# A change to a kernel

A Trainium2 kernel in raw Bass. Each change is traced through the code before it is run; then its result is given, and at the end why.

## The inputs

From the reference program:

~~~python
kernel_name = 'mk_seq_postln_d1_jaxref_r4_790da4'
~~~

The reference program's inputs, by name, type and shape:

~~~text
L0_attn_x: float32 [2, 2048, 256]
L0_attn_norm_w: float32 [256]
L0_attn_norm_b: float32 [256]
L0_attn_in_proj_w: float32 [1024, 256]
L0_attn_conv_w: float32 [512, 1, 4]
L0_attn_conv_b: float32 [512]
L0_attn_x_proj_w: float32 [33, 512]
L0_attn_dt_w: float32 [512, 1]
L0_attn_dt_b: float32 [512]
L0_attn_A_log: float32 [512, 16]
L0_attn_D_skip: float32 [512]
L0_attn_out_proj_w: float32 [256, 512]
L0_ffn_router_w: float32 [256, 8]
L0_ffn_router_b: float32 [8]
L0_ffn_w1: float32 [8, 256, 1024]
L0_ffn_b1: float32 [8, 1024]
L0_ffn_w2: float32 [8, 1024, 256]
L0_ffn_b2: float32 [8, 256]
~~~

## The kernel

This version passes the check below. Parts that the changes do not touch are left out, as marked.

~~~python
from contextlib import ExitStack
import concourse.bass as bass
from concourse import mybir
F32 = mybir.dt.float32
BF16 = mybir.dt.bfloat16
U32 = mybir.dt.uint32
ALU = mybir.AluOpType
ACT = mybir.ActivationFunctionType
P = 128
DIM = 256
DI = 512
DG = DI // P
KD = DIM // P
NST = 16
TAPS = 4
BATCH, SEQ = 2, 2048
TOK = BATCH * SEQ
NT = TOK // P
SEC = 512
QT = SEC // P
NB = NST // QT
STEPS = NB * DG
TPB = SEQ // P
XR = 12
EXPERTS, HID, CAP = 8, 1024, 640
SLOTS = EXPERTS * CAP
ST = CAP // P
HG = HID // P
HALF = CAP // 2
ROW = DIM + 2
EPS = 1e-5
FAR = 1.0e6
LEAD = QT + 2
BACK = LEAD + QT
FULL = -(-(BACK + 2) // QT) * QT
RT = 10
LAG = 5
FT = 4
# ... lines 39 to 41 left out
ACC0 = 4
# ... lines 43 to 46 left out
def number(tile):
    return tile.section * QT + tile.within if isinstance(tile, Tile) else tile
def past(n):
    return number(n) + 1
class Tile:
    def __init__(self, section, within):
        self.section = section + within // QT if within // QT else section
        self.within = within % QT
    def __add__(self, n):
        return Tile(self.section, self.within + n)
    def __sub__(self, n):
        return Tile(self.section, self.within - n)
    def __rmul__(self, n):
        return self.section * (QT * n) + self.within * n
    def __floordiv__(self, n):
        return self.section if n == QT else self.section // (n // QT)
    def __mod__(self, n):
        return self.within if n == QT else (QT * self.section + self.within) % n
def build(nc, x, norm_w, norm_b, in_w, conv_w, conv_b, xp_w, dt_w, dt_b, a_log, d_skip, out_w,
          router_w, router_b, w1, b1, w2, b2, out):
    with ExitStack() as ctx:
        scope = [ctx]
        def sb(name, shape, dt=F32):
            return scope[0].enter_context(nc.sbuf_tensor(name, shape, dt))
        def sem(name):
            return ctx.enter_context(nc.semaphore(name))
        b_rows = nc.dram_tensor("b_rows", [NT // QT, NST, SEC], F32, kind="Internal").ap()
        slot_rows = nc.dram_tensor("slot_rows", [SLOTS, ROW], F32, kind="Internal").ap()
        y_rows = nc.dram_tensor("y_rows", [TOK, DIM], F32, kind="Internal").ap()
        banks = ctx.enter_context(nc.psum_tensor("banks", [P, 8, 512], F32))
        hT_ps = [banks[:, 2, :], banks[:, 3, :]]
        front_a, front_b = banks[:, 4, :], banks[:, 5, :]
        back_a, back_b = banks[:, 6, :], banks[:, 7, :]
        ident = sb("ident", [P, P])
# ... lines 81 to 90 left out
        out_sb = sb("out_sb", [P, DG, DIM])
# ... lines 92 to 104 left out
        skip_diag = sb("skip_diag", [P, DG, P])
# ... lines 106 to 135 left out
        acc = sb("acc", [P, 2, QT, DI])
        acc_tile = sb("acc_tile", [P, DI])
        y_tile = sb("y_tile", [P, DG, P])
# ... lines 139 to 225 left out
        acc_done = sem("acc_done")
        acct_done = sem("acct_done")
        acc_zeroed = sem("acc_zeroed")
        yT_psum = sem("yT_psum")
        y_done = sem("y_done")
        o_psum = sem("o_psum")
        r_done = sem("r_done")
# ... lines 233 to 254 left out
        pos_done = sem("pos_done")
# ... lines 256 to 282 left out
        def apart(eng):
            eng.nop(nofuse=True)
        SPANS = {"A": (0, NT),
# ... lines 286 to 293 left out
        def phases(names):
            ends = sorted({n for s in names for n in SPANS[s]} | {LEAD - 1, FULL, NT})
            return [(a, b, QT if a == FULL else 1, [s for s in names if SPANS[s][0] <= a and b <= SPANS[s][1]])
                    for a, b in zip(ends, ends[1:])]
        def tile_number(i, per, within):
            return i if per == 1 else Tile(i, within)
        def tcol(t):
            return bass.ds((t % QT) * P, P)
# ... lines 302 to 304 left out
            def load_expert(e, k):
                sp.dma_start(w1_sb[k][:, :, :], w1[e].rearrange("(k p) n -> p k n", p=P)).then_inc(w1_in[k], 16)
                sp.dma_start(w2_sb[k][:, :, :], w2[e].rearrange("(g p) n -> p g n", p=P)).then_inc(w2_in[k], 16)
# ... lines 308 to 377 left out
        def _(pool):
# ... lines 379 to 383 left out
            pool.iota(token_no[:, :], pattern=[[P, NT]], base=0, channel_multiplier=1,
                      allow_small_or_imprecise_dtypes=True).then_inc(masks_made, 1)
            pool.wait_ge(masks_made, 5)
            pool.affine_select(out=ident[:, :], in_=ident[:, :], compare_op=ALU.not_equal, fill=1.0, base=0,
# ... lines 388 to 400 left out
            pool.memset(taken[:, :], 0.0).then_inc(state_zeroed, 1)
            pool.memset(acc[:, :, :, :], 0.0).then_inc(state_zeroed, 1)
            pool.wait_ge(masks_made, 8)
            pool.wait_ge(empty_made, 2)
# ... lines 405 to 407 left out
            def make_u(c, k):
                j, g = k // DG, k % DG
                if k == 0:
                    pool.wait_ge(dx_done, past(QT * (c // QT) + QT))
                    pool.wait_ge(b_loaded, 16 * (c + 1) + 16)
                pool.wait_ge(scans_done, STEPS * c + k - 3 + SCAN0)
                apart(pool)
                pool.tensor_tensor(u[:, k % 4, :], dx[:, (c // QT) % 2, g, :], b_bc[:, c % 2, j, :],
                                   ALU.mult).then_inc(u_ready, 1)
            def make_delta(f, c, scanning):
                pool.wait_ge(sprelu_done, past(f + 1))
                pool.wait_ge(spln_done, number(f + 1))
                if scanning:
                    pool.wait_ge(scans_done, STEPS * QT * (c // QT) + SCAN0)
                apart(pool)
                pool.tensor_tensor(delta[:, (f // QT) % 2, :, tcol(f)], sp_ln[:, :, :], sp_relu[:, :, :],
                                   ALU.add).then_inc(delta_done, 1)
            def make_dx(f):
                pool.wait_ge(delta_done, past(f + 1))
                pool.wait_ge(xc_done, past(f + 1))
                apart(pool)
                pool.tensor_tensor(dx[:, (f // QT) % 2, :, tcol(f)], delta[:, (f // QT) % 2, :, tcol(f)],
                                   xc[:, f % RT, :, :], ALU.mult).then_inc(dx_done, 1)
            def number_rows(q):
                pool.wait_ge(scattered, 32 * q + 16)
                apart(pool)
                pool.tensor_copy(rows[:, :, DIM + 1], token_no[:, bass.ds(number(q), 1)].to_broadcast([P, 2]))\
                    .then_inc(ids_done, 1)
# ... lines 436 to 465 left out
            def add_rows(e, k):
# ... lines 467 to 470 left out
                for t in range(ST):
                    pool.wait_ge(eow_done, past(ST * e + t + 1))
                    apart(pool)
                    pool.indirect_dma_start(
                        y_rows[:, :], bass.IndirectOffsetOnAxis(ap=gidx[:, k, t:t + 1], axis=0), eo_w[:, k, t, :],
                        None, bounds_check=TOK - 1, oob_is_err=False, compute_op=ALU.add).then_inc(added, 16)
            with pool.Fori(0, EXPERTS // 2) as pair:
                e = 2 * pair
                for k in range(2):
                    add_rows(e + k, k)
            for s in range(NT // FT):
                now = slice(s * FT, (s + 1) * FT)
                pool.wait_ge(fmv_done, FT * (s + 1))
                pool.tensor_scalar(fveps[:, now], fmv[:, now, 1], EPS, None, ALU.add).then_inc(fveps_done, 1)
                pool.wait_ge(fveps_done, s + 1)
                pool.tensor_tensor(frstd[:, now], fveps[:, now], mhalf[:, :], ALU.pow).then_inc(frstd_done, 1)
        @block.scalar
        def _(act):
# ... lines 489 to 503 left out
            act.wait_ge(state_zeroed, 11)
            def decay(c, k):
                j, g = k // DG, k % DG
                if k == 0:
                    act.wait_ge(delta_done, past(QT * (c // QT) + QT))
                act.wait_ge(scans_done, STEPS * c + k - 3 + SCAN0)
                apart(act)
                act.activation(decays[k % 4], delta[:, (c // QT) % 2, g, :], ACT.Exp,
                               scale=nega[:, bass.ds((c % QT) * NB + j, 1), g]).then_inc(decay_ready, 1)
            def clear_acc(p):
                act.wait_ge(acct_done, number(p + 1))
                act.activation(acc[:, (p // QT) % 2, p % QT, :], zero[:, 0:1].to_broadcast([P, DI]), ACT.Copy)\
                    .then_inc(acc_zeroed, 1)
            def front_inverse_std(t):
                act.wait_ge(mv1_done, number(t + 1))
                apart(act)
                act.activation(veps[:, 0:1], mv[:, 1:2], ACT.Ln, bias=eps[:, 0:1]).then_inc(veps1_done, 1)
                act.wait_ge(veps1_done, number(t + 1))
                act.activation(rstd[:, 0:1], veps[:, 0:1], ACT.Exp, scale=-0.5).then_inc(rstd1_done, 1)
            def back_inverse_std(p):
                act.wait_ge(mv2_done, number(p + 1))
                apart(act)
                act.activation(veps2[:, :], mv2[:, 1:2], ACT.Ln, bias=eps[:, 0:1]).then_inc(veps2_done, 1)
                act.wait_ge(veps2_done, number(p + 1))
                act.activation(rstd2[:, :], veps2[:, :], ACT.Exp, scale=-0.5).then_inc(rstd2_done, 1)
            def take_xnT(t):
                act.wait_ge(xnT_psum, past(t + 1))
                act.wait_ge(z_psum, past(t))
                for k in range(KD):
                    act.activation(xnT[:, k, :], front_a[:, k * P:(k + 1) * P], ACT.Identity,
                                   bias=nb_sb[:, k:k + 1], scale=nw_sb[:, k:k + 1]).then_inc(xnT_done, 1)
            def take_xi(t):
                act.wait_ge(xi_psum, number(t + 1))
                act.wait_ge(conv_psum, past(t))
                act.wait_ge(xi_done, past(2 * t))
                apart(act)
                act.activation(xi[:, :, 0:TAPS - 1], halo[:, t // TPB, :, :], ACT.Copy).then_inc(halo_in, 1)
                ps = front_b.rearrange("p (g t) -> p g t", g=DG)
                act.activation(xi[:, :, TAPS - 1:], ps, ACT.Copy).then_inc(xi_done, 1)
                act.wait_ge(halo_in, number(t + 1))
                apart(act)
                act.activation(halo[:, t // TPB, :, :], ps[:, :, P - TAPS + 1:P], ACT.Copy).then_inc(xi_done, 1)
            def take_z_xc(b, back, q):
                act.preload_act_table_set("silu_and_others")
                act.wait_ge(z_psum, past(b + 1))
                if back:
                    act.wait_ge(y_done, past(q + 1))
                act.activation(sz[:, b % RT, :, :], front_a.rearrange("p (g t) -> p g t", g=DG),
                               ACT.Silu).then_inc(sz_done, 1)
                act.wait_ge(conv_psum, past(b + 1))
                act.wait_ge(xc_done, past(b))
                for g in range(DG):
                    act.activation(xc_tile[:, g, :], front_b[:, g * P:(g + 1) * P], ACT.Silu,
                                   bias=cb_sb[:, g:g + 1]).then_inc(xct_done, 1)
                act.preload_act_table_set("natural_log_exp_and_others")
            def keep_xc(b, back, q):
                act.wait_ge(xct_done, DG * (b + 1))
                if back:
                    act.wait_ge(yT_psum, past(q + 1))
                act.activation(xc[:, b % RT, :, :], xc_tile[:, :, :], ACT.Copy).then_inc(xc_done, 1)
            def take_xp(t, bank):
                act.wait_ge(xp_psum, number(t + 1))
                act.wait_ge(b_stored, 16 * t + 16)
                act.activation(bt_tile[:, :], bank[0:1 + NST, 0:P], ACT.Copy).then_inc(xp_done, 1)
                act.wait_ge(dt_psum, past(t))
                act.activation(xp0[0:1, :], bank[0:1, 0:P], ACT.Copy).then_inc(xp_done, 1)
                act.activation(c_sb[:, (t // QT) % 3, t % QT, :], bank[:, P:P + NST], ACT.Copy)\
                    .then_inc(xp_done, 1)
            def softplus_part(b, n, bank):
                v = bank.rearrange("p (g t) -> p g t", g=DG)
                if n == 0:
                    act.wait_ge(dt_psum, past(b + 1))
                    act.wait_ge(delta_done, past(b))
                    act.activation(sp_ln[:, :, :], v, ACT.Abs).then_inc(spabs_done, 1)
                if n == 1:
                    act.activation(sp_relu[:, :, :], v, ACT.Relu).then_inc(sprelu_done, 1)
                if n == 2:
                    act.wait_ge(spabs_done, number(b + 1))
                    act.activation(sp_ln[:, :, :], sp_ln[:, :, :], ACT.Exp, scale=-1.0).then_inc(spexp_done, 1)
                if n == 3:
                    act.wait_ge(spexp_done, number(b + 1))
                    act.activation(sp_ln[:, :, :], sp_ln[:, :, :], ACT.Ln, bias=1.0).then_inc(spln_done, 1)
            def fill_rows(q):
                act.wait_ge(x1_done, past(q + 1))
                act.wait_ge(scattered, 32 * q + 16)
                act.activation(rows[:, :, 0:DIM],
                               x1_tile[:, :].rearrange("p (a d) -> p a d", a=1).to_broadcast([P, 2, DIM]), ACT.Copy)\
                    .then_inc(x1_copied, 1)
            def take_x1T(q):
                act.wait_ge(x1T_psum, past(q + 1))
                act.activation(x1T[:, :, :].rearrange("p k t -> p (k t)"), back_a[:, 0:KD * P], ACT.Copy)\
                    .then_inc(x1T_done, 1)
            def gate_exps(p):
                act.wait_ge(negmax_done, number(p + 1))
                act.wait_ge(gate_done, past(p))
                act.activation(gexp[:, :], logits[:, :], ACT.Exp, bias=negmax[:, 0:1], accum_out=gden[:, 0:1])\
                    .then_inc(gexp_done, 1)
                act.activation(gtop[:, :], top8[:, 0:2], ACT.Exp, bias=negmax[:, 0:1]).then_inc(gexp_done, 1)
            def fill(t, second, last):
                take_xnT(t)
                if second:
                    keep_xc(t - 1, False, t)
                    take_xp(t - 1, back_b)
                take_xi(t)
                front_inverse_std(t + 1)
                if second:
                    for n in range(4):
                        softplus_part(t - 1, n, back_a)
                if not last:
                    take_z_xc(t, False, t)
            act.preload_act_table_set("natural_log_exp_and_others")
            act.wait_ge(state_zeroed, 11)
            front_inverse_std(0)
            for first, last, per, stages in phases("ABCDR"):
                with act.Fori(first // per, last // per) as loop:
                    for within in range(per):
                        i = tile_number(loop, per, within)
                        t, c, p, q = i, i - LEAD, i - BACK, i - BACK - 1
                        if "C" not in stages and "A" in stages:
                            fill(t, "B" in stages, last == LEAD)
                            continue
                        for k in range(STEPS):
                            if "C" in stages:
                                decay(c, k)
                            if "R" in stages and k == 2:
                                back_inverse_std(q)
                            if "B" in stages and k == 3:
                                take_z_xc(t - 1, "R" in stages, q)
                            if "B" in stages and k == 4:
                                keep_xc(t - 1, "R" in stages, q)
                            if "R" in stages and k == 4:
                                take_x1T(q)
                            if "R" in stages and k == 5:
                                fill_rows(q)
                            if "A" in stages and k == 6:
                                take_xnT(t)
                            if "R" in stages and k == 9:
                                gate_exps(q)
                            if "A" in stages and k == 9:
                                take_xi(t)
                            if "B" in stages and k == 10:
                                if "C" in stages:
                                    act.wait_ge(acc_done, QT * NST * (c // QT) + ACC0)
                                take_xp(t - 1, front_a)
                            if "D" in stages and k == 11:
                                clear_acc(p)
# ... lines 650 to 656 left out
            def gelu(e, k):
                act.wait_ge(down_psum, past(ST * e))
                for m in range(HG):
                    act.wait_ge(up_psum, HG * e + m + 1)
                    pair = banks[:, 2 * (m % 2):2 * (m % 2) + 2, 0:HALF]
                    act.activation(hid[:, m, :].rearrange("p (a b) -> p a b", a=2), pair, ACT.Gelu,
                                   bias=b1_sb[:, e, m:m + 1]).then_inc(gelu_done, 1)
# ... lines 664 to 674 left out
        @block.tensor
        def _(pe):
            pe.wait_ge(masks_made, 8)
            def state_sums(c, k):
                j, tt = k // DG, k % DG
                if tt == 0:
                    pe.wait_ge(scans_done, STEPS * c + DG * (j + 1) + SCAN0)
                pe.wait_ge(acc_done, STEPS * c + k - 1 + ACC0)
                if k in (0, 5, 6, 7, 8, 12, 13, 14, 15):
                    for n in range(1):
                        pe.matmul(hT_ps[k % 2][:, 0:P], ident[:, :], ident[:, :], start=True, stop=True)
                for g in range(DG):
                    mm = pe.transpose(hT_ps[k % 2][:, g * P:(g + 1) * P], h[:, j % 2, g, tt * P:(tt + 1) * P],
                                      ident[:, :])
                mm.then_inc(hT_psum, 1)
            def x_norm_T(t):
                pe.wait_ge(xn_done, number(t + 1))
                pe.wait_ge(sz_done, past(t))
                for k in range(KD):
                    mm = pe.transpose(front_a[:, k * P:(k + 1) * P], xn[:, k * P:(k + 1) * P], ident[:, :])
                mm.then_inc(xnT_psum, 1)
            def project_in(half, bank, m):
                for k in range(KD):
                    mm = pe.matmul(bank[:, m * P:(m + 1) * P],
                                   in_sb[:, k, half * DI + m * P:half * DI + (m + 1) * P], xnT[:, k, :],
                                   start=(k == 0), stop=(k == KD - 1))
                return mm
            def convolve(g):
                for j in range(TAPS):
                    mm = pe.matmul(front_b[:, g * P:(g + 1) * P], conv_diag[:, g, j, :], xi[:, g, j:j + P],
                                   start=(j == 0), stop=(j == TAPS - 1))
                return mm
            def project_x(b, bank):
                pe.wait_ge(xct_done, DG * (b + 1))
                for g in range(DG):
                    pe.matmul(bank[0:1 + NST, 0:P], xp_sb[:, g, 0:1 + NST], xc_tile[:, g, :],
                              start=(g == 0), stop=(g == DG - 1))
                for g in range(DG):
                    mm = pe.matmul(bank[:, P:P + NST], xc_tile[:, g, :], xp_sb[:, g, 1 + NST:],
                                   start=(g == 0), stop=(g == DG - 1))
                mm.then_inc(xp_psum, 1)
            def project_dt(t, bank):
                pe.wait_ge(xp_done, past(3 * (t + 1)))
                for g in range(DG):
                    mm = pe.matmul(bank[:, g * P:(g + 1) * P], dt_sb[:, g * P:(g + 1) * P], xp0[:, :],
                                   start=True, stop=True)
                mm.then_inc(dt_psum, 1)
            def y_channels(p, g0, g1):
                for g in range(g0, g1):
                    pe.matmul(back_a[:, g * P:(g + 1) * P], acc_tile[:, g * P:(g + 1) * P], ident[:, :],
                              start=True, stop=False)
                    mm = pe.matmul(back_a[:, g * P:(g + 1) * P], skip_diag[:, g, :],
                                   xc[:, p % RT, g, :], start=False, stop=True)
                return mm
            def project_out(p, g0, g1):
                for g in range(g0, g1):
                    mm = pe.matmul(back_b[:, 0:DIM], y_tile[:, g, :], out_sb[:, g, :],
                                   start=(g == 0), stop=(g == DG - 1))
                return mm
            def x1_T(p):
                pe.wait_ge(x1_done, past(p + 1))
                for k in range(KD):
                    mm = pe.transpose(back_a[:, k * P:(k + 1) * P], x1_tile[:, k * P:(k + 1) * P], ident[:, :])
                mm.then_inc(x1T_psum, 1)
            def route(p):
                pe.wait_ge(x1T_done, past(p + 1))
                pe.wait_ge(r_done, past(p + 1))
                for k in range(KD):
                    mm = pe.matmul(back_b[:, 0:EXPERTS], x1T[:, k, :], rw_sb[:, k, :],
                                   start=(k == 0), stop=(k == KD - 1))
                mm.then_inc(lg_psum, 1)
            def count(p):
                pe.wait_ge(mask_done, number(p + 1))
                pe.matmul(back_b[:, 0:EXPERTS], upper_b[:, :], mask_b[:, :], start=True, stop=True)
                pe.matmul(back_b[:, EXPERTS:2 * EXPERTS], ones_b[:, :], mask_b[:, :], start=True, stop=True)\
                    .then_inc(cnt_psum, 1)
            def fill(t, second):
                b = t - 1
                x_norm_T(t)
                if second:
                    project_x(b, back_b)
                pe.wait_ge(xnT_done, KD * (t + 1))
                if second:
                    pe.wait_ge(xct_done, DG * t)
                else:
                    pe.wait_ge(in_proj_in, 16)
                for m in range(DG):
                    mm = project_in(0, front_b, m)
                mm.then_inc(xi_psum, 1)
                if second:
                    pe.wait_ge(sprelu_done, past(b))
                    project_dt(b, back_a)
                for m in range(DG):
                    mm = project_in(1, front_a, m)
                mm.then_inc(z_psum, 1)
                pe.wait_ge(xi_done, past(2 * (t + 1)))
                if not second:
                    pe.wait_ge(weights_in, 16 * 3)
                    pe.wait_ge(small_in, 16 * 10)
                    pe.wait_ge(consts_made, 2 + DG * TAPS + DG)
                    pe.wait_ge(state_zeroed, 11)
                for g in range(DG):
                    mm = convolve(g)
                mm.then_inc(conv_psum, 1)
            for first, last, per, stages in phases("ABCDR"):
                with pe.Fori(first // per, last // per) as loop:
                    for within in range(per):
                        i = tile_number(loop, per, within)
                        t, b, c, p, q = i, i - 1, i - LEAD, i - BACK, i - BACK - 1
                        if "C" not in stages and "A" in stages:
                            fill(t, "B" in stages)
                            continue
                        for k in range(STEPS):
                            if "C" in stages:
                                state_sums(c, k)
                            if "A" in stages and k == 0:
                                x_norm_T(t)
                            if "R" in stages and k == 0:
                                route(q)
                            if "A" in stages and k == 1:
                                pe.wait_ge(xnT_done, KD * (t + 1))
                                pe.wait_ge(xct_done, DG * t)
                                project_in(0, front_b, 0)
                                project_in(0, front_b, 1)
                            if "A" in stages and k == 2:
                                project_in(0, front_b, 2)
                                project_in(0, front_b, 3).then_inc(xi_psum, 1)
                            if "D" in stages and k == 3:
                                pe.wait_ge(acct_done, number(p + 1))
                                pe.wait_ge(x1T_done, past(p))
                                y_channels(p, 0, 2)
                            if "D" in stages and k == 3:
                                y_channels(p, 2, DG).then_inc(yT_psum, 1)
                            if "R" in stages and k == 5:
                                count(q)
                            if "B" in stages and k == 4:
                                if "A" in stages:
                                    pe.wait_ge(xnT_done, KD * (t + 1))
                                project_x(b, front_a)
                            if "B" in stages and k == 6:
                                if "A" in stages:
                                    pe.wait_ge(xi_done, past(2 * (t + 1)))
                                project_dt(b, front_b)
                            if "D" in stages and k == 7:
                                pe.wait_ge(y_done, past(p + 1))
                                pe.wait_ge(pos_done, past(2 * p))
                                project_out(p, 0, 2)
                            if "D" in stages and k == 8:
                                project_out(p, 2, DG).then_inc(o_psum, 1)
                            if "A" in stages and k == 9:
                                pe.wait_ge(xi_done, past(2 * (t + 1)))
                                pe.wait_ge(sprelu_done, past(b + 1))
                                convolve(0)
                            if "A" in stages and k == 9:
                                convolve(1)
                            if "A" in stages and k == 10:
                                convolve(2)
                            if "A" in stages and k == 10:
# ... lines 833 to 840 left out
                            if "A" in stages and k == 12:
                                project_in(1, front_a, 3).then_inc(z_psum, 1)
                            if "D" in stages and k == 13:
                                x1_T(p)
            def gathered_T(e, k, kd):
                if kd == 0:
                    pe.wait_ge(xg_in[k], 8 * (e - k) + 16)
                pe.wait_ge(xgT_done, past(KD * e + kd))
                for t in range(ST):
                    mm = pe.transpose(banks[:, 6:8, :].rearrange("p a b -> p (a b)")[:, t * P:(t + 1) * P],
                                      xg[:, k, t, kd * P:(kd + 1) * P], ident[:, :])
                mm.then_inc(xgT_psum, 1)
# ... lines 853 to 883 left out
        def _(dve):
            def scan_step(c, k):
                j, g = k // DG, k % DG
                if g == 0:
                    dve.wait_ge(carry_saved, NB * c + j - 1 + CARRY0)
                dve.wait_ge(decay_ready, STEPS * c + k + 1)
                dve.wait_ge(u_ready, STEPS * c + k + 1 + U0)
                if g == 0:
                    dve.wait_ge(hT_psum, DG * (NB * c + j) - 4 + HT0)
                dve.tensor_tensor_scan(h[:, j % 2, g, :], decays[k % 4], u[:, k % 4, :],
                                       carry[:, c // TPB, bass.ds((c % QT) * NB + j, 1), g],
                                       ALU.mult, ALU.add).then_inc(scans_done, 1)
            def save_carry(c, j):
                dve.wait_ge(scans_done, STEPS * c + DG * (j + 1) + SCAN0)
                apart(dve)
                dve.tensor_copy(carry[:, c // TPB, bass.ds((c % QT) * NB + j, 1), :]
                                .rearrange("p a g -> p (a g)"), h[:, j % 2, :, SEC - 1])\
                    .then_inc(carry_saved, 1)
            def add_state(c, k):
                j, tt = k // DG, k % DG
                n = STEPS * c + k
                if k == 0:
                    dve.wait_ge(acc_zeroed, QT * (c // QT) - QT + ACCZ0)
                    dve.wait_ge(xp_done, past(3 * QT * (c // QT) + 3 * QT))
                dve.wait_ge(hT_psum, n + 1 + HT0)
                dve.wait_ge(acc_done, n - 3 + ACC0)
                a = acc[:, (c // QT) % 2, tt, :]
                dve.scalar_tensor_tensor(out=a, in0=hT_ps[tt % 2],
                                         scalar=c_sb[:, (c // QT) % 3, tt, bass.ds((c % QT) * NB + j, 1)],
                                         in1=a, op0=ALU.mult, op1=ALU.add).then_inc(acc_done, 1)
            def take_acc(p):
                dve.wait_ge(acc_done, QT * NST * (p // QT) + QT * NST + ACC0)
                dve.wait_ge(yT_psum, past(p))
                apart(dve)
                dve.tensor_copy(acc_tile[:, :], acc[:, (p // QT) % 2, p % QT, :]).then_inc(acct_done, 1)
            def front_stats(t):
                dve.wait_ge(x_loaded, 16 * (t + 1))
                dve.bn_stats(stat[:, :], x_ring[:, t % XR, :]).then_inc(st1_done, 1)
            def front_mean(t):
                dve.wait_ge(st1_done, number(t + 1))
                apart(dve)
                dve.bn_aggr(mv[:, :], stat[:, :]).then_inc(mv1_done, 1)
            def front_norm(t):
                dve.wait_ge(rstd1_done, number(t + 1))
                dve.wait_ge(xnT_psum, past(t))
                dve.tensor_scalar(xn[:, :], x_ring[:, t % XR, :], mv[:, 0:1], rstd[:, 0:1],
                                  ALU.subtract, ALU.mult).then_inc(xn_done, 1)
            def gate_y(p):
                dve.wait_ge(yT_psum, past(p + 1))
                dve.wait_ge(o_psum, past(p))
                dve.tensor_tensor(y_tile[:, :, :], back_a.rearrange("p (g t) -> p g t", g=DG),
                                  sz[:, p % RT, :, :], ALU.mult).then_inc(y_done, 1)
            def residual(p):
                dve.wait_ge(o_psum, past(p + 1))
                dve.wait_ge(x1_done, past(p))
                dve.scalar_tensor_tensor(out=r_tile[:, :], in0=x_ring[:, p % XR, :], scalar=2.0,
                                         in1=back_b[:, 0:DIM], op0=ALU.mult, op1=ALU.add)\
                    .then_inc(r_done, 1)
            def residual_stats(p):
                dve.wait_ge(r_done, past(p + 1))
                dve.bn_stats(stat2[:, :], r_tile[:, :]).then_inc(st2_done, 1)
            def residual_mean(p):
                dve.wait_ge(st2_done, number(p + 1))
                apart(dve)
                dve.bn_aggr(mv2[:, :], stat2[:, :]).then_inc(mv2_done, 1)
            def norm_x1(p):
                dve.wait_ge(rstd2_done, number(p + 1))
                dve.wait_ge(y_stored, 16 * p + 16)
                dve.wait_ge(x1_copied, past(p))
                dve.wait_ge(x1T_psum, past(p))
                dve.tensor_scalar(x1_tile[:, :], r_tile[:, :], mv2[:, 0:1], rstd2[:, 0:1],
                                  ALU.subtract, ALU.mult).then_inc(x1_done, 1)
            def choose(q, part):
                if part == 0:
                    dve.wait_ge(lg_psum, number(q + 1))
                    dve.wait_ge(gexp_done, past(2 * q))
                    dve.tensor_tensor(logits[:, :], back_b[:, 0:EXPERTS], rb_sb[:, :], ALU.add)\
                        .then_inc(lg_done, 1)
                if part == 1:
                    dve.wait_ge(lg_done, past(q + 1))
                    apart(dve)
                    dve.max(top8[:, :], logits[:, :]).then_inc(top_done, 1)
                if part == 2:
                    dve.wait_ge(top_done, number(q + 1))
                    apart(dve)
                    dve.max_index(idx8[:, :], top8[:, :], logits[:, :]).then_inc(idx_done, 1)
                    dve.tensor_scalar(negmax[:, :], top8[:, 0:1], -1.0, None, ALU.mult).then_inc(negmax_done, 1)
                if part == 3:
                    dve.wait_ge(idx_done, number(q + 1))
                    dve.tensor_copy(idxf[:, :], idx8[:, 0:2]).then_inc(idxf_done, 1)
                if part == 4:
                    dve.wait_ge(idxf_done, number(q + 1))
                    for k in range(2):
                        dve.tensor_scalar(choice[:, k, :], iota8[:, :], idxf[:, k:k + 1], None, ALU.is_equal)\
                            .then_inc(choice_done, 1)
                if part == 5:
                    dve.wait_ge(choice_done, 2 * (q + 1))
                    dve.wait_ge(cnt_psum, past(q))
                    dve.tensor_tensor(mask_b[:, :], choice[:, 0, :], choice[:, 1, :], ALU.add)\
                        .then_inc(mask_done, 1)
            def gate_weights(q, part):
                if part == 0:
                    dve.wait_ge(gexp_done, past(2 * q + 2))
                    dve.reciprocal(grec[:, :], gden[:, :]).then_inc(grec_done, 1)
                if part == 1:
                    dve.wait_ge(grec_done, number(q + 1))
                    dve.wait_ge(scattered, 32 * q + 16)
                    dve.tensor_scalar(rows[:, :, DIM], gtop[:, :], grec[:, 0:1], None, ALU.mult)\
                        .then_inc(gate_done, 1)
            def place(q, part):
                if part == 0:
                    dve.wait_ge(cnt_psum, past(q + 1))
                    dve.wait_ge(taken_done, past(q))
                    dve.tensor_tensor(pos[:, :], back_b[:, 0:EXPERTS], taken[:, :], ALU.add)\
                        .then_inc(pos_done, 1)
                if part == 1:
                    dve.wait_ge(pos_done, past(2 * q + 1))
                    dve.tensor_tensor(taken[:, :], back_b[:, EXPERTS:2 * EXPERTS], taken[:, :], ALU.add)\
                        .then_inc(pos_done, 1)
                if part == 2:
                    dve.wait_ge(pos_done, past(2 * q + 2))
                    dve.tensor_tensor(pick[:, :, :], choice[:, :, :],
                                      pos[:, :].rearrange("p (a e) -> p a e", a=1).to_broadcast([P, 2, EXPERTS]),
                                      ALU.mult).then_inc(taken_done, 1)
                if part == 3:
                    dve.wait_ge(taken_done, past(q + 1))
                    dve.tensor_reduce(posk[:, :], pick[:, :, :], mybir.AxisListType.X, ALU.add)\
                        .then_inc(pick_done, 1)
                if part == 4:
                    dve.wait_ge(pick_done, number(q + 1))
                    dve.scalar_tensor_tensor(out=slotf[:, :], in0=idxf[:, :], scalar=float(CAP), in1=posk[:, :],
                                             op0=ALU.mult, op1=ALU.add).then_inc(slotf_done, 1)
                    dve.tensor_scalar(over[:, :], posk[:, :], float(CAP), FAR, ALU.is_ge, ALU.mult)\
                        .then_inc(over_done, 1)
                if part == 5:
                    dve.wait_ge(slotf_done, number(q + 1))
                    dve.wait_ge(over_done, number(q + 1))
                    dve.wait_ge(scattered, 32 * q + 16)
                    dve.tensor_tensor(slot[:, :], slotf[:, :], over[:, :], ALU.add).then_inc(slot_done, 1)
            dve.memset(empty_row[:, 0:ROW - 1], 0.0).then_inc(empty_made, 1)
            dve.memset(empty_row[:, ROW - 1:ROW], FAR).then_inc(empty_made, 1)
# ... lines 1025 to 1029 left out
            dve.tensor_copy(upper_b[:, :], upper[:, :]).then_inc(consts_made, 1)
            for g in range(DG):
                for j in range(TAPS):
                    dve.tensor_scalar(conv_diag[:, g, j, :], ident[:, :], cw_sb[:, g, j:j + 1], None, ALU.mult)\
                        .then_inc(consts_made, 1)
            for g in range(DG):
                dve.tensor_scalar(skip_diag[:, g, :], ident[:, :], ds_sb[:, g:g + 1], None, ALU.mult)\
                    .then_inc(consts_made, 1)
            dve.wait_ge(state_zeroed, 11)
            for first, last, per, stages in phases("ACEDR"):
                with dve.Fori(first // per, last // per) as loop:
                    for within in range(per):
                        i = tile_number(loop, per, within)
                        t, c, p, q = i, i - LEAD, i - BACK, i - BACK - 1
                        for k in range(STEPS):
                            if "C" in stages:
                                scan_step(c, k)
                            if "R" in stages and k == 1:
                                norm_x1(q)
                            if "A" in stages and k == 1:
                                front_norm(t)
                            if "D" in stages and k == 5:
                                take_acc(p)
                            if "R" in stages and k in (6, 7, 8):
                                choose(q, 2 * (k - 6))
                            if "D" in stages and k == 9:
                                gate_y(p)
                            if "R" in stages and k in (10, 11, 12):
                                place(q, 2 * (k - 10))
                            if "A" in stages and k == 11:
                                front_stats(t + 1)
                            if "D" in stages and k == 14:
                                residual_stats(p)
                            if "E" in stages and k < LAG:
                                add_state(c - 1, k + STEPS - LAG)
                            if "C" in stages and k >= LAG:
# ... lines 1066 to 1072 left out
                            if "R" in stages and k == 9:
                                gate_weights(q, 0)
                            if "R" in stages and k in (10, 11, 12):
                                place(q, 2 * (k - 10) + 1)
                            if "R" in stages and k == 10:
                                gate_weights(q, 1)
                            if "A" in stages and k == 11:
                                front_mean(t + 1)
                            if "D" in stages and k == 13:
                                residual(p)
                            if "D" in stages and k == 14:
                                residual_mean(p)
            def take_gathered(e, k):
                dve.wait_ge(xg_in[k], 8 * (e - k) + 16)
                dve.wait_ge(landed, past(e))
                dve.tensor_copy(gidx[:, k, :], xg[:, k, :, ROW - 1]).then_inc(gidx_done, 1)
                for kd in range(KD):
                    dve.wait_ge(xgT_psum, KD * e + kd + 1)
                    dve.tensor_copy(xgT[:, k, kd, :],
                                    banks[:, 6:8, :].rearrange("p a b -> p (a b)")[:, 0:CAP])\
                        .then_inc(xgT_done, 1)
            def weigh(e, k, following):
# ... lines 1095 to 1098 left out
                for t in range(ST):
                    dve.wait_ge(down_psum, past(ST * e + t + 1))
                    dve.tensor_tensor(eo[:, t, :], banks[:, 4 + (ST * k + t) % 2, 0:DIM], b2_bc[:, e, :],
                                      ALU.add).then_inc(eob_done, 1)
                    dve.wait_ge(eob_done, ST * e + t + 1 + EOB0)
                    dve.tensor_scalar(eo_w[:, k, t, :], eo[:, t, :], xg[:, k, t, DIM:DIM + 1], None, ALU.mult)\
# ... lines 1105 to 1113 left out
            def minus_mean_rstd(s):
                now = slice(s * FT, (s + 1) * FT)
                dve.wait_ge(frstd_done, s + 1)
                dve.scalar_tensor_tensor(out=nmr[:, now], in0=fmv[:, now, 0], scalar=-1.0, in1=frstd[:, now],
                                         op0=ALU.mult, op1=ALU.mult).then_inc(fnmr_done, 1)
            for s in range(NT // FT):
                dve.wait_ge(yt_in[s], 16)
# ... lines 1121 to 1128 left out
_INS = ["x", "norm_w", "norm_b", "in_proj_w", "conv_w", "conv_b", "x_proj_w", "dt_w", "dt_b", "A_log", "D_skip",
        "out_proj_w", "router_w", "router_b", "w1", "b1", "w2", "b2"]
def kernel(**inputs):
# ... lines 1132 to 1137 left out
    for name in _INS:
        part = "L0_ffn_" if name in ("router_w", "router_b", "w1", "b1", "w2", "b2") else "L0_attn_"
# ... lines 1140 to 1152 left out
        args.append(nc.dram_tensor(f"in_{name}_dram", a.shape, _mybir.dt.from_np(a.dtype), kind="ExternalInput").ap())
    out = nc.dram_tensor("out_0_dram", (TOK, DIM), F32, kind="ExternalOutput").ap()
# ... lines 1155 to 1158 left out
~~~

## The check

Each version is built for the chip and then run in the instruction-level simulator with its race detector on. The run must end, and the outputs must be finite and agree with the reference within bounds. A version can fail by a data race, a semaphore race, a deadlock, NaN or inf, wrong values, a read of memory that it has not written, or a refusal by the build. The simulator fills memory that was never written with NaN and refuses most reads of bytes that still belong to an earlier tile.

## Change 1, to the kernel above

~~~diff
--- before.py
+++ after.py
@@ -510,8 +510,14 @@
                 apart(act)
                 act.activation(decays[k % 4], delta[:, (c // QT) % 2, g, :], ACT.Exp,
                                scale=nega[:, bass.ds((c % QT) * NB + j, 1), g]).then_inc(decay_ready, 1)
+            def take_acc(p):
+                act.wait_ge(acc_done, QT * NST * (p // QT) + QT * NST + ACC0)
+                act.wait_ge(yT_psum, past(p))
+                apart(act)
+                act.activation(acc_tile[:, :], acc[:, (p // QT) % 2, p % QT, :], ACT.Copy).then_inc(acct_done, 1)
             def clear_acc(p):
                 act.wait_ge(acct_done, number(p + 1))
+                apart(act)
                 act.activation(acc[:, (p // QT) % 2, p % QT, :], zero[:, 0:1].to_broadcast([P, DI]), ACT.Copy)\
                     .then_inc(acc_zeroed, 1)
             def front_inverse_std(t):
@@ -611,6 +617,15 @@
                         softplus_part(t - 1, n, back_a)
                 if not last:
                     take_z_xc(t, False, t)
+            def drain(p, q, stages):
+                if "R" in stages:
+                    back_inverse_std(q)
+                if "D" in stages:
+                    take_acc(p)
+                if "R" in stages:
+                    take_x1T(q)
+                    fill_rows(q)
+                    gate_exps(q)
             act.preload_act_table_set("natural_log_exp_and_others")
             act.wait_ge(state_zeroed, 11)
             front_inverse_std(0)
@@ -619,8 +634,11 @@
                     for within in range(per):
                         i = tile_number(loop, per, within)
                         t, c, p, q = i, i - LEAD, i - BACK, i - BACK - 1
-                        if "C" not in stages and "A" in stages:
-                            fill(t, "B" in stages, last == LEAD)
+                        if "C" not in stages:
+                            if "A" in stages:
+                                fill(t, "B" in stages, last == LEAD)
+                            else:
+                                drain(p, q, stages)
                             continue
                         for k in range(STEPS):
                             if "C" in stages:
@@ -637,6 +655,8 @@
                                 fill_rows(q)
                             if "A" in stages and k == 6:
                                 take_xnT(t)
+                            if "D" in stages and k == 7:
+                                take_acc(p)
                             if "R" in stages and k == 9:
                                 gate_exps(q)
                             if "A" in stages and k == 9:
@@ -681,8 +701,7 @@
                     pe.wait_ge(scans_done, STEPS * c + DG * (j + 1) + SCAN0)
                 pe.wait_ge(acc_done, STEPS * c + k - 1 + ACC0)
                 if k in (0, 5, 6, 7, 8, 12, 13, 14, 15):
-                    for n in range(1):
-                        pe.matmul(hT_ps[k % 2][:, 0:P], ident[:, :], ident[:, :], start=True, stop=True)
+                    pe.matmul(hT_ps[k % 2][:, 0:P], ident[:, :], ident[:, :], start=True, stop=True)
                 for g in range(DG):
                     mm = pe.transpose(hT_ps[k % 2][:, g * P:(g + 1) * P], h[:, j % 2, g, tt * P:(tt + 1) * P],
                                       ident[:, :])
@@ -719,16 +738,16 @@
                     mm = pe.matmul(bank[:, g * P:(g + 1) * P], dt_sb[:, g * P:(g + 1) * P], xp0[:, :],
                                    start=True, stop=True)
                 mm.then_inc(dt_psum, 1)
-            def y_channels(p, g0, g1):
+            def y_channels(p, g0, g1, bank):
                 for g in range(g0, g1):
-                    pe.matmul(back_a[:, g * P:(g + 1) * P], acc_tile[:, g * P:(g + 1) * P], ident[:, :],
+                    pe.matmul(bank[:, g * P:(g + 1) * P], acc_tile[:, g * P:(g + 1) * P], ident[:, :],
                               start=True, stop=False)
-                    mm = pe.matmul(back_a[:, g * P:(g + 1) * P], skip_diag[:, g, :],
+                    mm = pe.matmul(bank[:, g * P:(g + 1) * P], skip_diag[:, g, :],
                                    xc[:, p % RT, g, :], start=False, stop=True)
                 return mm
-            def project_out(p, g0, g1):
+            def project_out(p, g0, g1, bank):
                 for g in range(g0, g1):
-                    mm = pe.matmul(back_b[:, 0:DIM], y_tile[:, g, :], out_sb[:, g, :],
+                    mm = pe.matmul(bank[:, 0:DIM], y_tile[:, g, :], out_sb[:, g, :],
                                    start=(g == 0), stop=(g == DG - 1))
                 return mm
             def x1_T(p):
@@ -776,13 +795,32 @@
                 for g in range(DG):
                     mm = convolve(g)
                 mm.then_inc(conv_psum, 1)
+            def drain(p, q, stages):
+                if "D" in stages:
+                    pe.wait_ge(acct_done, number(p + 1))
+                    pe.wait_ge(y_done, past(p))
+                    y_channels(p, 0, DG, front_a).then_inc(yT_psum, 1)
+                if "R" in stages:
+                    pe.wait_ge(pos_done, past(2 * q))
+                    route(q)
+                if "D" in stages:
+                    pe.wait_ge(y_done, past(p + 1))
+                    pe.wait_ge(r_done, past(p))
+                    project_out(p, 0, DG, front_b).then_inc(o_psum, 1)
+                if "R" in stages:
+                    count(q)
+                if "D" in stages:
+                    x1_T(p)
             for first, last, per, stages in phases("ABCDR"):
                 with pe.Fori(first // per, last // per) as loop:
                     for within in range(per):
                         i = tile_number(loop, per, within)
                         t, b, c, p, q = i, i - 1, i - LEAD, i - BACK, i - BACK - 1
-                        if "C" not in stages and "A" in stages:
-                            fill(t, "B" in stages)
+                        if "C" not in stages:
+                            if "A" in stages:
+                                fill(t, "B" in stages)
+                            else:
+                                drain(p, q, stages)
                             continue
                         for k in range(STEPS):
                             if "C" in stages:
@@ -802,9 +840,9 @@
                             if "D" in stages and k == 3:
                                 pe.wait_ge(acct_done, number(p + 1))
                                 pe.wait_ge(x1T_done, past(p))
-                                y_channels(p, 0, 2)
+                                y_channels(p, 0, 2, back_a)
                             if "D" in stages and k == 3:
-                                y_channels(p, 2, DG).then_inc(yT_psum, 1)
+                                y_channels(p, 2, DG, back_a).then_inc(yT_psum, 1)
                             if "R" in stages and k == 5:
                                 count(q)
                             if "B" in stages and k == 4:
@@ -818,9 +856,9 @@
                             if "D" in stages and k == 7:
                                 pe.wait_ge(y_done, past(p + 1))
                                 pe.wait_ge(pos_done, past(2 * p))
-                                project_out(p, 0, 2)
+                                project_out(p, 0, 2, back_b)
                             if "D" in stages and k == 8:
-                                project_out(p, 2, DG).then_inc(o_psum, 1)
+                                project_out(p, 2, DG, back_b).then_inc(o_psum, 1)
                             if "A" in stages and k == 9:
                                 pe.wait_ge(xi_done, past(2 * (t + 1)))
                                 pe.wait_ge(sprelu_done, past(b + 1))
@@ -911,11 +949,6 @@
                 dve.scalar_tensor_tensor(out=a, in0=hT_ps[tt % 2],
                                          scalar=c_sb[:, (c // QT) % 3, tt, bass.ds((c % QT) * NB + j, 1)],
                                          in1=a, op0=ALU.mult, op1=ALU.add).then_inc(acc_done, 1)
-            def take_acc(p):
-                dve.wait_ge(acc_done, QT * NST * (p // QT) + QT * NST + ACC0)
-                dve.wait_ge(yT_psum, past(p))
-                apart(dve)
-                dve.tensor_copy(acc_tile[:, :], acc[:, (p // QT) % 2, p % QT, :]).then_inc(acct_done, 1)
             def front_stats(t):
                 dve.wait_ge(x_loaded, 16 * (t + 1))
                 dve.bn_stats(stat[:, :], x_ring[:, t % XR, :]).then_inc(st1_done, 1)
@@ -928,16 +961,16 @@
                 dve.wait_ge(xnT_psum, past(t))
                 dve.tensor_scalar(xn[:, :], x_ring[:, t % XR, :], mv[:, 0:1], rstd[:, 0:1],
                                   ALU.subtract, ALU.mult).then_inc(xn_done, 1)
-            def gate_y(p):
+            def gate_y(p, bank):
                 dve.wait_ge(yT_psum, past(p + 1))
                 dve.wait_ge(o_psum, past(p))
-                dve.tensor_tensor(y_tile[:, :, :], back_a.rearrange("p (g t) -> p g t", g=DG),
+                dve.tensor_tensor(y_tile[:, :, :], bank.rearrange("p (g t) -> p g t", g=DG),
                                   sz[:, p % RT, :, :], ALU.mult).then_inc(y_done, 1)
-            def residual(p):
+            def residual(p, bank):
                 dve.wait_ge(o_psum, past(p + 1))
                 dve.wait_ge(x1_done, past(p))
                 dve.scalar_tensor_tensor(out=r_tile[:, :], in0=x_ring[:, p % XR, :], scalar=2.0,
-                                         in1=back_b[:, 0:DIM], op0=ALU.mult, op1=ALU.add)\
+                                         in1=bank[:, 0:DIM], op0=ALU.mult, op1=ALU.add)\
                     .then_inc(r_done, 1)
             def residual_stats(p):
                 dve.wait_ge(r_done, past(p + 1))
@@ -1036,11 +1069,34 @@
                 dve.tensor_scalar(skip_diag[:, g, :], ident[:, :], ds_sb[:, g:g + 1], None, ALU.mult)\
                     .then_inc(consts_made, 1)
             dve.wait_ge(state_zeroed, 11)
+            def drain(c, p, q, stages):
+                if "E" in stages:
+                    for n in range(STEPS - LAG, STEPS):
+                        add_state(c - 1, n)
+                if "R" in stages:
+                    norm_x1(q)
+                if "D" in stages:
+                    gate_y(p, front_a)
+                if "R" in stages:
+                    for part in range(6):
+                        choose(q, part)
+                if "D" in stages:
+                    residual(p, front_b)
+                    residual_stats(p)
+                    residual_mean(p)
+                if "R" in stages:
+                    for part in range(6):
+                        place(q, part)
+                    gate_weights(q, 0)
+                    gate_weights(q, 1)
             for first, last, per, stages in phases("ACEDR"):
                 with dve.Fori(first // per, last // per) as loop:
                     for within in range(per):
                         i = tile_number(loop, per, within)
                         t, c, p, q = i, i - LEAD, i - BACK, i - BACK - 1
+                        if "C" not in stages and "A" not in stages:
+                            drain(c, p, q, stages)
+                            continue
                         for k in range(STEPS):
                             if "C" in stages:
                                 scan_step(c, k)
@@ -1048,12 +1104,10 @@
                                 norm_x1(q)
                             if "A" in stages and k == 1:
                                 front_norm(t)
-                            if "D" in stages and k == 5:
-                                take_acc(p)
                             if "R" in stages and k in (6, 7, 8):
                                 choose(q, 2 * (k - 6))
                             if "D" in stages and k == 9:
-                                gate_y(p)
+                                gate_y(p, back_a)
                             if "R" in stages and k in (10, 11, 12):
                                 place(q, 2 * (k - 10))
                             if "A" in stages and k == 11:
@@ -1079,7 +1133,7 @@
                             if "A" in stages and k == 11:
                                 front_mean(t + 1)
                             if "D" in stages and k == 13:
-                                residual(p)
+                                residual(p, back_b)
                             if "D" in stages and k == 14:
                                 residual_mean(p)
             def take_gathered(e, k):
~~~

### Trace

1. The diff, hunk by hunk.
- ACT: `take_acc(p)` is added (waits `acc_done`, `yT_psum`; reads `acc`, writes `acc_tile`, increments `acct_done`). `clear_acc` gains `apart(act)`.
- ACT: `drain` is added: `back_inverse_std(q)`, `take_acc(p)`, `take_x1T(q)`, `fill_rows(q)`, `gate_exps(q)`. It runs when neither C nor A is in `stages`.
- ACT: the steady loop calls `take_acc(p)` at k == 7.
- PE: a one-trip `for n in range(1)` is unrolled. `y_channels` and `project_out` take a bank.
- PE: `drain` is added, with y in `front_a` (bank 4) and the out-projection in `front_b` (bank 5); route, count and x1_T stay in banks 6 and 7.
- DVE: `take_acc` is removed. `gate_y` and `residual` take a bank. `drain(c, p, q, stages)` is added: five `add_state`, then `norm_x1`, `gate_y`, `choose`, `residual` and its statistics, `place`, `gate_weights`.

2. Numbers. LEAD = 6, BACK = 10, FULL = 12, NT = 32, STEPS = 16, LAG = 5. The SPANS entries after A are left out, but c = i-6, p = i-10 and q = i-11 over 32 tiles give C = 6..37, D = 10..41, R = 11..42. E must cover c-1 = 31, so it includes i = 38. The drain therefore covers i = 38..42, and the last steady trip is i = 37 with c = 31, p = 27, q = 26.

3. `take_acc` on ACT: are its operands and orderings sound? The copy is SBUF to SBUF in fp32, which ScalarE may do. The read of `acc` waits `acc_done >= 64*(p//4) + 64 + ACC0`. The overwrite of `acc_tile` waits `yT_psum >= p+1`, so `y_channels(p-1)` has read it. Later DVE writes of that `acc` half wait `acc_zeroed`, which ACT raises in `clear_acc` after `acct_done >= p+1`. At c = 4m, `add_state` needs 4(m-1) clears, and `clear_acc(4m-5)` belongs to the previous trip. The order is supplied by these waits.

4. Steady loop: does moving `acct_done` to ACT k == 7 close a cycle with PE k == 3? PE has issued `state_sums(c,0..3)` and waits for `acct_done`. ACT reaches k == 7 after `decay(c,7)`, which needs scans 0..3 of c. Its `take_xnT(t)` at k == 6 needs `x_norm_T(t)` at PE k == 0 and z of t-1 from the previous trip. At p%4 == 0, `take_acc` needs `add_state(c-1,15)`, issued by DVE at k == 4, whose `hT_psum` comes from the previous PE trip. DVE k == 4 scans need `hT_psum` up to 16c. None of these needs PE beyond k == 3, so the steady loop proceeds.

5. Missing clears in the drain. `clear_acc(28..31)` no longer runs. The largest printed wait on `acc_zeroed` is for c//4 = 7, that is 28-4 = 24 plus ACCZ0, and clears up to p = 27 have run by i = 37. No printed wait is starved.

6. Front banks on entry to the drain: could an old ACT read of bank 4 or 5 overlap? The last users are `project_x(31, front_a)` and `project_dt(31, front_b)` at i = 32. PE passed `xp_done >= past(96)` before project_dt, covering bank 4's reads. Bank 5's softplus reads precede `sprelu_done` and `spln_done`, which Pool awaits before `delta_done`. ACT's decay for c = 28 awaits that, and scans then feed PE. Both banks are free.

7. The boundary from i = 37 to i = 38, PE side. At i = 37 the loop runs `state_sums(31,13)` and then, also at k == 13, `x1_T(27)`, before `state_sums(31,14)` and `state_sums(31,15)`. `x1_T` begins `pe.wait_ge(x1_done, past(p + 1))`, that is 29. What base does `x1_done` have? `residual(0)` runs at i = 10, before `norm_x1(0)` at i = 11, and waits for `past(0)` = 1, so the base is at least 1. `x1_T(0)` waits for 2 and must read x1 of tile 0, so the base is 1. The value 29 therefore requires 28 calls, the last being `norm_x1(27)`, with q = 27 at i = 38.

8. The same boundary, DVE side. The old order at i = 38 was k = 0: `add_state(31,11)`; k = 1: `norm_x1(27)` before `add_state(31,12)`. So x1_done reached 29 while PE stood at k == 13. The new `drain(32, 28, 27, ...)` starts with `for n in range(STEPS - LAG, STEPS): add_state(c - 1, n)`, n = 11..15, and only then runs `norm_x1(q)`.

9. Running it by hand, counts relative to 16*31 + HT0. After `state_sums(31,13)` hT_psum stands at 14. `state_sums(31,13)` itself waits for `acc_done` at 12 steps, which add 11 supplies.
- `add_state(31,11)` needs 12: passes.
- `add_state(31,12)` needs 13: passes.
- `add_state(31,13)` needs 14: passes.
- `add_state(31,14)` needs 15. That increment comes from `state_sums(31,14)`, which sits behind `x1_T(27)` on PE.
PE waits for x1_done = 29, from `norm_x1(27)`, which sits behind `add_state(31,14)` on DVE. Can either be overtaken? The Trainium skill's PSUM page says the VectorE queue is strict FIFO, and its TensorE page allows only weight loads to be pulled ahead, with matmuls in program order. Each wait sits in its own engine's stream ahead of the instruction the other needs.

10. Could another engine supply either count? `x1_done` is incremented only in `norm_x1` after the base, and `hT_psum` only in `state_sums` after its base. The lines left out between PE k == 10 and k == 12 lie before x1_T and cannot move `state_sums(31,14)`. ACT at i = 38 issues `back_inverse_std(27)` and then waits in `take_acc(28)` for all of section 7's adds, so it also stops, but it is not part of the core cycle.

11. Remaining places, briefly. PE's drain route after y_channels, with `pos_done` past(2q), guards bank 7 against `place(q-1)`. `gate_y` and `residual` read the banks that PE's drain writes. Neither is reached, since PE never leaves i = 37. The steady trips keep their orders, so no race or wrong value is met earlier.

12. Weighing. The cycle between PE `x1_T(27)` and DVE `add_state(31,14)` holds on every schedule and comes before any other drain work. The forecast is that the instructions wait on each other for ever at the entry to the drain.

Verdict before the run: it deadlocks (chance of passing: 3 in 100).

### Result

The version deadlocked.

~~~text
DeadlockException: Deadlock detected!
simulate(): machine quiescent with 9 timeline(s) still parked — deadlock:
  Core 0: DVE waits for PE, PE waits for DVE.
  The program has branches, so an instruction said to be still to come may never run.
  Core 0: DVE is stuck at I-10856 (EventSemaphore, just before kernel.py:949): hT_psum (Sem140) is 514 and must be >= 515. PE I-6304 (Matmult, kernel.py:706) adds 1 on each pass of its loop, and PE is stuck in that loop at I-6471; 15 more instructions would add to it.
  Core 0: PE is stuck at I-6471 (Matmult, kernel.py:756): x1_done (Sem152) is 28 and must be >= 29. DVE I-10865 (TensorScalarPtr, kernel.py:987) would add 1, but comes 6 instructions after I-10856, where DVE is stuck; 2 more instructions would add to it.
  Core 0: SP is stuck at I-11444 (FusedRegOps, just before kernel.py:348): x1_done (Sem152) is 28 and must be >= 29. DVE I-10865 (TensorScalarPtr, kernel.py:987) would add 1, but comes 6 instructions after I-10856, where DVE is stuck; 2 more instructions would add to it.
  Core 0: ACT is stuck at I-4092 (RegisterAlu, just before kernel.py:517): acc_done (Sem141) is 514 and must be >= 516. DVE I-10848 (TensorScalarPtr, kernel.py:949) adds 1 on each pass of its loop, and DVE is stuck in that loop at I-10856; 4 more instructions would add to it.
  Core 0: PL is stuck at I-1933 (RegisterAlu): slot_done (Sem175) is 27 and must be >= 28. DVE I-10910 (TensorTensor, kernel.py:1055) would add 1, but comes 34 instructions
~~~

## Trying a fix

Step 9 found this fault: `hT_psum` 514 against 515 is DVE in `add_state(31,14)`, and `x1_done` 28 against 29 is PE in `x1_T(27)`. `norm_x1(27)` must precede the adds; the SP and ACT lines only follow.

~~~diff
--- before.py
+++ after.py
@@ -1071,9 +1071,9 @@
             dve.wait_ge(state_zeroed, 11)
             def drain(c, p, q, stages):
+                if "R" in stages:
+                    norm_x1(q)
                 if "E" in stages:
                     for n in range(STEPS - LAG, STEPS):
                         add_state(c - 1, n)
-                if "R" in stages:
-                    norm_x1(q)
                 if "D" in stages:
                     gate_y(p, front_a)
~~~

`norm_x1(27)` needs `back_inverse_std(27)`, `fill_rows(26)`, `x1_T(26)` and an earlier store, none of which needs the last five adds. PE then passes `x1_T(27)` and feeds adds 14 and 15, which free `take_acc(28)`. No count changes. The remaining risk is the drain itself, never reached before: its bank handovers and waits trace through to i = 42, so a hidden second fault seems unlikely. Chance of passing: 88 in 100.

The patched version passed the check.

The run confirms that with `norm_x1(q)` first the drain ends with right outputs; the patched version was not run on a chip. It cures the fault and keeps the change's work. It orders more than the fault asks: `norm_x1(27)` must precede `add_state(31, 14)`, not all five adds. The failing run had finished `add_state(31, 11)` to `add_state(31, 13)` without it; they now stand behind it, and so does `state_sums(31, 13)`, which waits for `add_state(31, 11)`. Nor was the drain never reached before: in the failing run DVE and ACT had entered it, and PE had not. The forecast's tracing to i = 42 also rested on left-out lines.

## Why change 1 failed

The rule is that a wait must not stand ahead, in an in-order engine, of work that its own release depends on. It comes from the code's waits and from the Trainium skill's pages: the PSUM page for VectorE's strict FIFO, the TensorE page for matmuls in program order. Before the change, `norm_x1(q)` ran at k = 1, before `add_state(c - 1, 12)`. A chip would hang as well (not run).

The trace in hindsight. The forecast was right, and for the real cause; steps 7 to 9 decided it. Step 2 inferred the left-out SPANS entries from the offsets of c, p and q, and step 10 assumed that no unseen line increments the two semaphores; the message's counts fit the first, and its named incrementers support the second. Step 10's view that ACT stops in `take_acc(28)` is confirmed by the message. Step 12 goes too far in saying that the cycle comes before any other drain work: the message has ACT past the issue of `back_inverse_std(27)` and DVE past `add_state(31, 13)`, both in the drain. The failing run did not test steps 5, 6 and 11 on the later drain trips. The patched version ran those trips and passed, which agrees with their view of the clears and the front banks, though no hunk was tested alone.

To carry over. When a software-pipelined loop's tail is rewritten as straight-line code, trace its first trip against the other engine's last steady trip: a step that the old loop interleaved among the leftover iterations may release the very engine that feeds them.
